# A change to a kernel

A Trainium2 kernel in Tile. Each change is traced through the code before it is run; then its result is given, and at the end why.

## The reference

~~~python
import numpy as np
import jax
import jax.numpy as jnp
def _softmax(x, axis=-1):
    return jax.nn.softmax(x, axis=axis)
def _gelu(x):
    return jax.nn.gelu(x, approximate=True)
def _silu(x):
    return jax.nn.silu(x)
def _sigmoid(x):
    return jax.nn.sigmoid(x)
def _layernorm(x, axis=-1, eps=1e-05):
    m = jnp.mean(x, axis=axis, keepdims=True)
    v = jnp.var(x, axis=axis, keepdims=True)
    return (x - m) / jnp.sqrt(v + eps)
def _scatter_add(tgt, idx, src, axis=0):
    return tgt.at[idx].add(src)
def _segment_sum(src, seg, n):
    return jax.ops.segment_sum(src, seg, n)
kernel_name = 'mk_seq_postln_d1_jaxref_r4_66ff6c'
def setup_inputs(seed: int=0):
    np.random.seed(seed)
    _w = jnp.asarray
    def _L0_attn_setup():
        import jax, jax.numpy as jnp
        import numpy as np
        HID = 512
        H = 16
        QLR = 384
        KVLR = 128
        DN = 128
        DR = 64
        DV = 128
        DQ = DN + DR
        B = 2
        S = 512
        THETA = 10000.0
        EPS = 1e-06
        def rms_norm(x, w, eps=EPS):
            x32 = x.astype(jnp.float32)
            var = jnp.mean(x32 * x32, axis=-1, keepdims=True)
            return (w * (x32 * jax.lax.rsqrt(var + eps))).astype(x.dtype)
        def rotate_half(x):
            x1, x2 = jnp.split(x, 2, axis=-1)
            return jnp.concatenate((-x2, x1), axis=-1)
        def rope_tables(seq_len, dim, base=THETA):
            inv_freq = 1.0 / base ** (jnp.arange(0, dim, 2, dtype=jnp.float32) / dim)
            t = jnp.arange(seq_len, dtype=jnp.float32)
            freqs = jnp.outer(t, inv_freq)
            emb = jnp.concatenate((freqs, freqs), -1)
            return (jnp.cos(emb), jnp.sin(emb))
        key = jax.random.key(seed)
        ks = jax.random.split(key, 8)
        sd = lambda fan_in: 1.0 / np.sqrt(fan_in)
        return {'hidden_states': jax.random.normal(ks[0], (B, S, HID), jnp.float32), 'w_qa': jax.random.normal(ks[1], (QLR, HID), jnp.float32) * sd(HID), 'q_a_ln_w': jnp.ones((QLR,), jnp.float32), 'w_qb': jax.random.normal(ks[2], (H * DQ, QLR), jnp.float32) * sd(QLR), 'w_kva': jax.random.normal(ks[3], (KVLR + DR, HID), jnp.float32) * sd(HID), 'kv_a_ln_w': jnp.ones((KVLR,), jnp.float32), 'w_kvb': jax.random.normal(ks[4], (H * (DN + DV), KVLR), jnp.float32) * sd(KVLR), 'w_o': jax.random.normal(ks[5], (HID, H * DV), jnp.float32) * sd(H * DV)}
    _L0_attn_in = _L0_attn_setup()
    def _L0_ffn_setup():
        import jax, jax.numpy as jnp
        import numpy as np
        key = jax.random.key(seed)
        k1, k2, k3, k4 = jax.random.split(key, 4)
        B, S, D_IN, D_OUT = (4, 1024, 512, 512)
        x = jax.random.normal(k1, (B, S, D_IN), dtype=jnp.float32)
        weight = jax.random.normal(k2, (D_OUT, D_IN), dtype=jnp.float32) * 0.02
        scale_weight = jax.random.uniform(k3, (D_OUT,), dtype=jnp.float32, minval=0.5, maxval=1.5)
        bias = jax.random.normal(k4, (D_OUT,), dtype=jnp.float32) * 0.02
        return {'x': x, 'weight': weight, 'scale_weight': scale_weight, 'bias': bias}
    _L0_ffn_in = _L0_ffn_setup()
    _d = {'L0_attn_hidden_states': _L0_attn_in['hidden_states'], 'L0_attn_w_qa': _L0_attn_in['w_qa'], 'L0_attn_q_a_ln_w': _L0_attn_in['q_a_ln_w'], 'L0_attn_w_qb': _L0_attn_in['w_qb'], 'L0_attn_w_kva': _L0_attn_in['w_kva'], 'L0_attn_kv_a_ln_w': _L0_attn_in['kv_a_ln_w'], 'L0_attn_w_kvb': _L0_attn_in['w_kvb'], 'L0_attn_w_o': _L0_attn_in['w_o'], 'L0_ffn_weight': _L0_ffn_in['weight'], 'L0_ffn_scale_weight': _L0_ffn_in['scale_weight'], 'L0_ffn_bias': _L0_ffn_in['bias']}
    _x0 = _d['L0_attn_hidden_states']
    _d['L0_attn_hidden_states'] = jax.random.normal(jax.random.fold_in(jax.random.key(seed), 1), (1, 2048, 512), dtype=_x0.dtype)
    del _x0
    return _d
def reference(L0_attn_hidden_states, L0_attn_w_qa, L0_attn_q_a_ln_w, L0_attn_w_qb, L0_attn_w_kva, L0_attn_kv_a_ln_w, L0_attn_w_kvb, L0_attn_w_o, L0_ffn_weight, L0_ffn_scale_weight, L0_ffn_bias):
    def _L0_attn_ref(hidden_states, w_qa, q_a_ln_w, w_qb, w_kva, kv_a_ln_w, w_kvb, w_o):
        import jax, jax.numpy as jnp
        import numpy as np
        HID = 512
        H = 16
        QLR = 384
        KVLR = 128
        DN = 128
        DR = 64
        DV = 128
        DQ = DN + DR
        B = 2
        S = 512
        THETA = 10000.0
        EPS = 1e-06
        def rms_norm(x, w, eps=EPS):
            x32 = x.astype(jnp.float32)
            var = jnp.mean(x32 * x32, axis=-1, keepdims=True)
            return (w * (x32 * jax.lax.rsqrt(var + eps))).astype(x.dtype)
        def rotate_half(x):
            x1, x2 = jnp.split(x, 2, axis=-1)
            return jnp.concatenate((-x2, x1), axis=-1)
        def rope_tables(seq_len, dim, base=THETA):
            inv_freq = 1.0 / base ** (jnp.arange(0, dim, 2, dtype=jnp.float32) / dim)
            t = jnp.arange(seq_len, dtype=jnp.float32)
            freqs = jnp.outer(t, inv_freq)
            emb = jnp.concatenate((freqs, freqs), -1)
            return (jnp.cos(emb), jnp.sin(emb))
        b, s, _ = hidden_states.shape
        scale = DQ ** (-0.5)
        cos, sin = rope_tables(s, DR)
        cq = rms_norm(hidden_states @ w_qa.T, q_a_ln_w)
        q = (cq @ w_qb.T).reshape(b, s, H, DQ).transpose(0, 2, 1, 3)
        q_nope, q_pe = (q[..., :DN], q[..., DN:])
        q_pe = q_pe * cos + rotate_half(q_pe) * sin
        ckv = hidden_states @ w_kva.T
        k_pe = ckv[..., KVLR:].reshape(b, s, 1, DR).transpose(0, 2, 1, 3)
        k_pe = k_pe * cos + rotate_half(k_pe) * sin
        ckv_l = rms_norm(ckv[..., :KVLR], kv_a_ln_w)
        kv = (ckv_l @ w_kvb.T).reshape(b, s, H, DN + DV).transpose(0, 2, 1, 3)
        k_nope, v = (kv[..., :DN], kv[..., DN:])
        q_full = jnp.concatenate([q_nope, q_pe], axis=-1)
        k_full = jnp.concatenate([k_nope, jnp.broadcast_to(k_pe, (b, H, s, DR))], axis=-1)
        scores = jnp.einsum('bhqd,bhkd->bhqk', q_full, k_full) * scale
        causal = jnp.triu(jnp.ones((s, s), dtype=bool), k=1)
        scores = jnp.where(causal, -jnp.inf, scores)
        attn = jax.nn.softmax(scores.astype(jnp.float32), axis=-1).astype(q_full.dtype)
        out = jnp.einsum('bhqk,bhkd->bhqd', attn, v)
        out = out.transpose(0, 2, 1, 3).reshape(b, s, H * DV)
        return out @ w_o.T
    def _L0_ffn_ref(x, weight, scale_weight, bias):
        import jax, jax.numpy as jnp
        import numpy as np
        w = weight * scale_weight[:, None]
        out = jnp.einsum('bsi,oi->bso', x, w) + bias
        return out
    x = L0_attn_hidden_states
    x = _layernorm(x + _L0_attn_ref(x, L0_attn_w_qa, L0_attn_q_a_ln_w, L0_attn_w_qb, L0_attn_w_kva, L0_attn_kv_a_ln_w, L0_attn_w_kvb, L0_attn_w_o), axis=-1)
    x = _layernorm(x + _L0_ffn_ref(x, L0_ffn_weight, L0_ffn_scale_weight, L0_ffn_bias), axis=-1)
    return x
_drawn_inputs = setup_inputs
def setup_inputs(seed=0):
    import zlib
    import numpy as np
    out = dict(_drawn_inputs(seed))
    spreads = {'L0_attn_q_a_ln_w': (1.0, 0.6), 'L0_attn_kv_a_ln_w': (1.0, 0.2)}
    factors = {'L0_ffn_bias': 3.389}
    for name, (base, spread) in spreads.items():
        noise = np.random.default_rng([zlib.crc32(name.encode()), seed]).standard_normal(out[name].shape)
        drawn = base * np.exp(spread * noise) if base else spread * noise
        out[name] = jnp.asarray(drawn.astype(out[name].dtype))
    for name, factor in factors.items():
        out[name] = (out[name] * factor).astype(out[name].dtype)
    return out
~~~

## The kernel

This version passes the check below.

~~~python
import math
from contextlib import ExitStack
import concourse.bass as bass
import concourse.tile as tile
from concourse import mybir
from concourse._compat import with_exitstack
from concourse.masks import make_identity
F16 = mybir.dt.float16
BF16 = mybir.dt.bfloat16
F32 = mybir.dt.float32
F32R = mybir.dt.float32r
AF = mybir.ActivationFunctionType
ALU = mybir.AluOpType
AX = mybir.AxisListType
PSUM = bass.MemoryType.PSUM
DRAM = bass.MemoryType.DRAM
P = 128
S = 2048
HID = 512
H = 16
LT = 3
KT = 4
NB = 4
QB = 512
NPAIR = H // 2
SM_SCALE = 192 ** -0.5
V_UP = 1024.0
P_UP = 16384.0
NEG = -1.0e30
def chunks(nk):
    if nk <= 512:
        return [[(0, max(nk, 256))]]
    if nk <= 1024:
        return [[(0, nk // 2), (nk // 2, nk // 2)]]
    if nk == 1152:
        return [[(0, 384), (384, 384)], [(768, 384)]]
    r = nk - 1024
    if r <= 512:
        return [[(0, 512), (512, 512)], [(1024, r)]]
    return [[(0, 512), (512, 512)], [(1024, r // 2), (1024 + r // 2, r // 2)]]
@with_exitstack
def mla_block(ctx: ExitStack, tc: tile.TileContext, a, out):
    nc = tc.nc
    dram = ctx.enter_context(tc.tile_pool(name="dram", bufs=1, space=DRAM))
    const = ctx.enter_context(tc.tile_pool(name="const", bufs=1))
    small = ctx.enter_context(tc.tile_pool(name="small", bufs=6))
    def move(queue, dst, src):
        queue.dma_start(dst.bitcast(F32), src.bitcast(F32))
    def split(ps, h, l, scale=None):
        if scale is None:
            nc.scalar.activation(h, ps, AF.Copy)
            nc.vector.tensor_tensor(l, ps, h.bitcast(F32), ALU.subtract)
        else:
            nc.scalar.activation(h, ps, AF.Copy, scale=scale)
            nc.vector.scalar_tensor_tensor(l, ps, scale, h.bitcast(F32), ALU.mult, ALU.subtract)
    cq_d = [dram.tile([P, 2, LT, QB], F32R, name=f"cq_d{b}") for b in range(NB)]
    wq_d = [dram.tile([P, 2, LT, 512], F32R, name=f"wq_d{g}") for g in range(4)]
    wpe_d = [dram.tile([P, 2, LT, 256], F32R, name=f"wpe_d{g}") for g in range(4)]
    wvo_d = [dram.tile([P, 2, 2, HID], F32R, name=f"wvo_d{p}") for p in range(NPAIR)]
    pe_d = [dram.tile([2, 2, P, QB], F32R, name=f"pe_d{g}") for g in range(2)]
    ot_d = [[dram.tile([P, 4, 256], F32, name=f"ot_d{b}_{p}") for p in range(NPAIR)] for b in range(NB)]
    ident = const.tile([P, P], F32, name="ident")
    make_identity(nc, ident)
    identb = const.tile([P, P], BF16, name="identb")
    nc.vector.tensor_copy(identb, ident)
    maskb = const.tile([P, P], BF16, name="maskb")
    nc.gpsimd.dma_start(maskb, a["mask"])
    ones = const.tile([P, 1], F32, name="ones")
    nhalf = const.tile([P, 4], F32, name="nhalf")
    nc.vector.memset(nhalf, -0.5)
    nc.scalar.activation(ones, nhalf[:, 0:1], AF.Copy, scale=-2.0)
    qln = const.tile([P, LT], F32, name="qln")
    nc.scalar.dma_start(qln, a["qln"])
    kvln = const.tile([P, 1], F32, name="kvln")
    nc.scalar.dma_start(kvln, a["kvln"])
    kvln_o = const.tile([P, 1], F32, name="kvln_o")
    nc.vector.tensor_scalar_mul(kvln_o, kvln, 1.0 / (V_UP * P_UP))
    rq = const.tile([P, S // P], F32, name="rq")
    ctx_kv = ctx.enter_context(ExitStack())
    kv = ctx_kv.enter_context(tc.tile_pool(name="kv", bufs=1))
    Kn = kv.tile([P, 2, S], F32R, name="Kn")
    Kp = kv.tile([P, 2, S], F32R, name="Kp")
    V = [kv.tile([P, 2, 4, P], F16, name=f"V{b}") for b in range(NB)]
    blk = ctx.enter_context(tc.tile_pool(name="blk", bufs=2, side="right"))
    ctx_p = ctx.enter_context(ExitStack())
    prj = ctx_p.enter_context(tc.tile_pool(name="prj", bufs=1, side="right"))
    psum = {}
    ctx_a = ctx.enter_context(ExitStack())
    psum["m"] = ctx_a.enter_context(tc.tile_pool(name="ps_m0", bufs=4, space=PSUM, side="right"))
    psum["s"] = ctx_a.enter_context(tc.tile_pool(name="ps_s0", bufs=2, space=PSUM))
    blk0 = ctx_a.enter_context(tc.tile_pool(name="blk0", bufs=2))
    pa = ctx_a.enter_context(tc.tile_pool(name="pa", bufs=1))
    pa2 = ctx_a.enter_context(tc.tile_pool(name="pa2", bufs=2))
    def split_tile(raw, n, name, step):
        h = pa.tile([P, KT, n], F32R, name=f"{name}_h")
        l = pa.tile([P, KT, n], F32R, name=f"{name}_l")
        for i in range(0, KT, step):
            split(raw[:, i : i + step], h[:, i : i + step], l[:, i : i + step])
        return h, l
    def weights_q(g, direct=None):
        if direct is None:
            wk = pa.tile([P, 4, P], F32, tag="wk", name=f"wk{g}")
            nc.scalar.dma_start(wk, a["wk"][:, 4 * g : 4 * g + 4])
        else:
            wk = direct[2]
        for lt in range(LT):
            sc = qln[:, lt : lt + 1]
            if direct is None:
                raw = pa2.tile([P, 256], F32, tag="wraw", name=f"rpe{g}_{lt}", bufs=3)
                nc.scalar.dma_start(raw, a["wpe"][:, lt, g])
            else:
                raw = direct[4][:, lt]
            if direct is None:
                to = pa2.tile([P, 2, 256], F32R, tag="st", name=f"wpst{g}_{lt}")
            else:
                to = direct[1][:, :, lt]
            split(raw, to[:, 0], to[:, 1], sc)
            move(nc.sync, wpe_d[g][:, :, lt], to)
        for lt in range(LT):
            sc = qln[:, lt : lt + 1]
            if direct is None:
                raw = pa2.tile([P, 4, P], F32, tag="wraw", name=f"wqb{g}_{lt}", bufs=3)
                nc.scalar.dma_start(raw, a["wqb"][g, :, lt])
            else:
                raw = direct[3][:, lt]
            ps = psum["m"].tile([P, 512], F32, tag="m", name=f"ps_wq{g}_{lt}")
            for j in range(4):
                nc.tensor.matmul(ps[:, j * P : (j + 1) * P], raw[:, j, :], wk[:, j, :], start=True, stop=True)
            st = pa2.tile([P, 2, 512], F32R, tag="st", name=f"wst{g}_{lt}")
            if direct is None:
                split(ps, st[:, 0], st[:, 1], sc)
                move(nc.sync, wq_d[g][:, :, lt], st)
            else:
                to = direct[0][:, :, lt]
                split(ps[:, :256], to[:, 0], to[:, 1], sc)
                split(ps[:, 256:], st[:, 0, 256:], st[:, 1, 256:], sc)
                move(nc.sync, wq_d[g][:, :, lt, :256], to)
                move(nc.sync, wq_d[g][:, :, lt, 256:], st[:, :, 256:])
            yield
    def weights_o(h, raw=None, pool=None):
        if raw is None:
            raw = load_o(h, pa, pa2, 3)
        wv, wo = raw
        ps = psum["m"].tile([P, 512], F32, tag="m", name=f"ps_wo{h}")
        nc.tensor.matmul(ps, wv, wo, start=True, stop=True)
        st = (pool or pa2).tile([P, 2, HID], F32R, tag="st", name=f"wost{h}", bufs=1 if pool else None)
        split(ps, st[:, 0], st[:, 1], kvln_o)
        move(nc.gpsimd if pool else nc.sync, wvo_d[h // 2][:, :, h % 2], st)
        yield
    def load_o(h, pool, pool2, bufs):
        wv = pool.tile([P, P], F32, tag="wv", name=f"wv{h}")
        wo = pool2.tile([P, HID], F32, tag="wraw", name=f"wo{h}", bufs=bufs)
        for t, k in ((wv, "wv"), (wo, "wo")):
            (nc.sync if pool is pa else nc.gpsimd).dma_start(t, a[k][:, h])
        return wv, wo
    def weights_later(pool):
        raw = None
        for h in range(H - 16, H + 1):
            nxt = load_o(h, pool, pool, 2) if h < H else None
            if raw:
                yield from weights_o(h - 1, raw, pool)
            raw = nxt
    def rsqrt(dst, ms, n, eps):
        t = small.tile([P, 4], F32, tag="rs", name="rs_t")
        nc.gpsimd.tensor_scalar_add(t[:, :n], ms, eps)
        nc.gpsimd.tensor_tensor(dst, t[:, :n], nhalf[:, :n], ALU.pow)
    def project_x(hb, wkv, wqa, direct=None, raws=None):
        b, o = hb // 2, (hb % 2) * 256
        half = slice(o, o + 256)
        xh = pa2.tile([P, KT, 256], F32R, tag="xh", name=f"xh{hb}")
        xl = pa2.tile([P, KT, 256], F32R, tag="xl", name=f"xl{hb}")
        for kt in range(0, KT, 2):
            if raws is None:
                xr = pa2.tile([P, 2, 256], F32, tag="wraw", name=f"xr{hb}_{kt}", bufs=3)
                nc.scalar.dma_start(xr, a["xT"][hb, :, kt : kt + 2])
            else:
                xr = raws[:, kt : kt + 2]
            split(xr, xh[:, kt : kt + 2], xl[:, kt : kt + 2])
        csk = pa.tile([P, 2, 2, 64], F32, tag="csk", name=f"csk{hb}")
        nc.scalar.dma_start(csk, a["csk"][hb])
        yield
        flip = []
        for i in range(2):
            ps = psum["m"].tile([P, 512], F32, tag="m", name=f"ps_kv{hb}_{i}")
            cols = slice(i * P, (i + 1) * P)
            n = 0
            for kt in range(KT):
                for x_, w_ in ((xh, wkv[0]), (xh, wkv[1]), (xl, wkv[0])):
                    nc.tensor.matmul(ps[:, :256], x_[:, kt, cols], w_[:, kt, :], start=n == 0, stop=n == 11)
                    n += 1
            junk = pa2.tile([P, P], F32, tag="junk", name="junk")
            ms = small.tile([P, 1], F32, tag="ms", name="ms")
            nc.scalar.activation(junk, ps[:, :P], AF.Square, scale=P ** -0.5, accum_out=ms)
            rot = pa2.tile([P, 2, 64], F32, tag="rot", name="rot")
            nc.vector.tensor_tensor(
                rot, ps[:, P:256].rearrange("p (a d) -> p a d", a=2), csk[:, i], ALU.mult
            )
            rk = small.tile([P, 2], F32, tag="rk", name="rk")
            rsqrt(rk[:, 0:1], ms, 1, 1e-6)
            nk = pa2.tile([P, P], F32, tag="nk", name="nk")
            nc.vector.tensor_scalar(nk, ps[:, :P], rk[:, 0:1], None, ALU.mult)
            kp = pa2.tile([P, 2, 64], F32, tag="kp", name="kp")
            for d in range(2):
                nc.gpsimd.tensor_tensor(kp[:, d, :], rot[:, 0, :], rot[:, 1, :], ALU.add)
            t = 2 * (hb % 2) + i
            vh, vl = V[b][:, 0, t, :], V[b][:, 1, t, :]
            nc.scalar.activation(vh, nk, AF.Copy, scale=V_UP)
            nc.vector.scalar_tensor_tensor(vl, nk, V_UP, vh, ALU.mult, ALU.subtract)
            flip.append((nk, kp))
            if i:
                query_norms()
            yield
        acc = pa2.tile([P, 256], F32, tag="acc", name=f"acc{hb}")
        for lt in range(LT):
            ps = psum["m"].tile([P, 512], F32, tag="m", name=f"ps_cq{hb}_{lt}")
            n = 0
            for kt in range(KT):
                for w_, x_ in ((wqa[0], xh), (wqa[0], xl), (wqa[1], xh)):
                    nc.tensor.matmul(
                        ps[:, :256], w_[:, kt, lt * P : (lt + 1) * P], x_[:, kt, :], start=n == 0, stop=n == 11
                    )
                    n += 1
            if direct is None:
                st = pa2.tile([P, 2, 256], F32R, tag="st", name=f"cqst{hb}_{lt}")
                split(ps[:, :256], st[:, 0], st[:, 1])
                move(nc.sync, cq_d[b][:, :, lt, half], st)
            else:
                split(ps[:, :256], direct[:, 0, lt, half], direct[:, 1, lt, half])
            sq = pa2.tile([P, 256], F32, tag="sq", name=f"sq{hb}_{lt}") if lt else acc
            nc.scalar.activation(sq, ps[:, :256], AF.Square, scale=(LT * P) ** -0.5)
            if lt:
                nc.gpsimd.tensor_tensor(acc, acc, sq, ALU.add)
            if lt == 1:
                pt = psum["m"].tile([P, 2, 2, P], F32, tag="m", name=f"ps_kt{hb}")
                for i, (nk, kp) in enumerate(flip):
                    nc.tensor.transpose(pt[:, 0, i, :], nk, ident)
                    nc.tensor.transpose(pt[:, 1, i, :], kp.rearrange("p a d -> p (a d)"), ident)
                cols = slice(hb * 256, (hb + 1) * 256)
                for k_, K in ((0, Kn), (1, Kp)):
                    split(pt[:, k_].rearrange("p a c -> p (a c)"), K[:, 0, cols], K[:, 1, cols])
            yield
        norms.append((hb, acc))
    norms = []
    def query_norms():
        while norms:
            hb, acc = norms.pop()
            ps = psum["m"].tile([P, 512], F32, tag="m", name=f"ps_rq{hb}")
            for t in range(2):
                nc.tensor.matmul(ps[:, t : t + 1], acc[:, t * P : (t + 1) * P], ones, start=True, stop=True)
            msq = small.tile([P, 2], F32, tag="msq", name="msq")
            nc.vector.tensor_copy(msq, ps[:, :2])
            rc = rq[:, 2 * hb : 2 * hb + 2]
            rsqrt(rc, msq, 2, 1e-6)
            nc.gpsimd.tensor_scalar_mul(rc, rc, SM_SCALE)
    state = {}
    def load_block(b):
        cq = prj.tile([P, 2, LT, QB], F32R, tag="cq", name=f"cq{b}")
        if b:
            move(nc.gpsimd, cq, cq_d[b])
        cs = prj.tile([P, 2, QB], F32, tag="cs", name=f"cs{b}")
        (nc.gpsimd if b else nc.sync).dma_start(cs, a["csq"][b])
        state["cq"], state["cs"] = cq, cs
    def project_pe(b, g, direct=None):
        w = prj.tile([P, 2, LT, 256], F32R, tag="wpe", name=f"wpe{b}_{g}") if direct is None else direct
        if direct is None:
            move(nc.gpsimd, w, wpe_d[g])
        cq, cs = state["cq"], state["cs"]
        prod = prj.tile([P, 2, 2, QB], F32, tag="prod", name=f"prod{b}_{g}")
        for x in range(2):
            ps = psum["m"].tile([P, QB], F32, tag="m", name=f"ps_pe{b}_{g}_{x}")
            n = 0
            for lt in range(LT):
                for i, k in ((0, 0), (0, 1), (1, 0)):
                    nc.tensor.matmul(
                        ps, w[:, i, lt, x * P : (x + 1) * P], cq[:, k, lt, :], start=n == 0, stop=n == 8
                    )
                    n += 1
            for k in range(2):
                nc.vector.tensor_tensor(prod[:, k, x, :], ps, cs[:, k ^ x, :], ALU.mult)
            yield
        rp, tp = prod[:, 0], prod[:, 1]
        eng = nc.vector if (b, g) == (0, 0) else nc.gpsimd
        eng.tensor_tensor(rp[:, 0, :], rp[:, 0, :], rp[:, 1, :], ALU.subtract)
        eng.tensor_tensor(rp[:, 1, :], tp[:, 0, :], tp[:, 1, :], ALU.add)
        ph = prj.tile([P, 2, QB], F32R, tag="ph", name=f"ph{b}_{g}")
        pl = tp.bitcast(F32R)
        nc.scalar.activation(ph, rp, AF.Copy)
        if b:
            nc.vector.tensor_tensor(pl, rp, ph.bitcast(F32), ALU.subtract)
        pe = blk.tile([P, 4, QB], F32R, tag="pe", name=f"pe{b}_{g}")
        if b == 0 or (b, g) == (1, 0):
            for j in range(4):
                q = slice(32 * j, 32 * j + 32)
                for x in range(2):
                    nc.scalar.activation(pe[32 * x : 32 * x + 32, j, :], rp[q, x, :], AF.Copy)
                    (nc.gpsimd if (b, g) == (0, 0) and j % 2 else nc.vector).tensor_tensor(
                        pe[64 + 32 * x : 96 + 32 * x, j, :], rp[q, x, :], ph[q, x, :].bitcast(F32), ALU.subtract
                    )
        else:
            for i, src in enumerate((ph, pl)):
                move(nc.gpsimd, pe_d[g % 2][i].rearrange("x p n -> p x n"), src)
            for i in range(2):
                for x in range(2):
                    r0 = 64 * i + 32 * x
                    move(
                        nc.gpsimd,
                        pe[r0 : r0 + 32],
                        pe_d[g % 2][i, x].rearrange("(j r) n -> r j n", j=4),
                    )
        state["pe", b, g] = pe
    def project_nope(b, p, direct=None):
        w = prj.tile([P, 2, LT, 256], F32R, tag="wq", name=f"wq{b}_{p}") if direct is None else direct
        c0 = (p % 2) * 256
        if direct is None:
            move(nc.gpsimd, w, wq_d[p // 2][:, :, :, c0 : c0 + 256])
        cq = state["cq"]
        qn = blk.tile([P, 2, 2, QB], F32R, tag="qn", name=f"qn{b}_{p}")
        for j in range(2):
            ps = psum["m"].tile([P, QB], F32, tag="m", name=f"ps_qn{b}_{p}_{j}")
            n = 0
            for lt in range(LT):
                for i, k in ((0, 0), (0, 1), (1, 0)):
                    nc.tensor.matmul(
                        ps, w[:, i, lt, j * P : (j + 1) * P], cq[:, k, lt, :], start=n == 0, stop=n == 8
                    )
                    n += 1
            split(ps, qn[:, 0, j, :], qn[:, 1, j, :], kvln)
            if j == 1:
                state["qn", b, p] = qn
            yield
    def project(b, p):
        if p == 0:
            load_block(b)
        if p % 2 == 0:
            yield from project_pe(b, p // 2)
        yield from project_nope(b, p)
    def score(ps, c0, w, b, p, j, qt, masked):
        qs = slice(qt * P, (qt + 1) * P)
        qn = state["qn", b, p]
        pe = state["pe", b, p // 2]
        qh, ql = qn[:, 0, j, qs], qn[:, 1, j, qs]
        qp = pe[:, 2 * (p % 2) + j, qs]
        ops = [(qh, Kn, 0), (qh, Kn, 1), (ql, Kn, 0), (qp, Kp, 0), (qp, Kp, 1)]
        n = 0
        for lhs, K, i in ops:
            nc.tensor.matmul(ps[:, :w], lhs, K[:, i, c0 : c0 + w], start=n == 0, stop=n == 4)
            if n == 1 and masked is not None and not (b and (b < 3 or j)):
                nc.tensor.matmul(ps[:, masked : masked + P], identb, maskb, start=False, stop=False)
            n += 1
        if masked is not None and (b and (b < 3 or j)):
            dg = ps[:, masked : masked + P]
            nc.vector.tensor_tensor(dg, dg, maskb, ALU.add)
    def head_scores(pool, b, p, j, qt, nk, prev):
        t = 4 * b + qt
        r = rq[:, t : t + 1]
        cks = chunks(nk)
        nt = len(cks)
        neg = small.tile([P, 2], F32, tag="neg", name="neg")
        tiles = []
        for ti, ck in enumerate(cks):
            if b == 2 and ti == 1:
                ps = psum["t"].tile([P, 1, 512], F32, tag="t", name=f"s{b}_{p}_{qt}_{j}_{ti}", bufs=2)
            else:
                ps = psum["s"].tile(
                    [P, 2, 512], F32, tag="s", name=f"s{b}_{p}_{qt}_{j}_{ti}", bufs=2 if b == 2 else 3
                )
            w = ck[0][1]
            for ci, (c0, w) in enumerate(ck):
                d = nk - P - c0
                score(ps[:, ci, :], c0, w, b, p, j, qt, d if 0 <= d < w else None)
            v = ps[:, : len(ck), :w]
            if ti == nt - 1 == 0:
                next(prev, None)
            nc.vector.tensor_reduce(neg[:, ti : ti + 1], v, axis=AX.XY, op=ALU.max, negate=True)
            tiles.append((v, ck[0][0], len(ck), w))
            if ti < nt - 1:
                next(prev, None)
                next(prev, None)
        bias = small.tile([P, 1], F32, tag="bias", name="bias")
        if nt == 1:
            nc.vector.tensor_scalar(bias, neg[:, 0:1], r, None, ALU.mult)
        else:
            nc.vector.tensor_scalar(bias, neg[:, 0:1], neg[:, 1:2], r, ALU.min, ALU.mult)
        for _ in prev:
            pass
        pr = pool.tile([P, nk], F32, tag="pr", name=f"pr{b}_{p}_{qt}_{j}")
        sums = small.tile([P, 2], F32, tag="sums", name="sums")
        for ti, (v, c0, n, w) in enumerate(tiles):
            nc.scalar.activation(
                pr[:, c0 : c0 + n * w].rearrange("p (a c) -> p a c", a=n),
                v,
                AF.Exp,
                bias=bias,
                scale=r,
                accum_out=sums[:, ti : ti + 1],
            )
        inv = small.tile([P, 1], F32, tag="inv", name="inv")
        if nt == 1:
            nc.vector.tensor_scalar(inv, sums[:, 0:1], 1.0 / P_UP, None, ALU.mult)
        else:
            nc.vector.tensor_scalar(inv, sums[:, 0:1], sums[:, 1:2], 1.0 / P_UP, ALU.add, ALU.mult)
        nc.vector.reciprocal(inv, inv)
        return pr, inv
    def head_probs(pool, b, p, j, qt, nk, PT, pr, inv):
        hl = pool.tile([P, 2, nk], F16, tag="hl", name=f"hl{b}_{p}_{qt}_{j}")
        step = nk if nk <= 1024 else nk // 2
        cuts = [slice(c, c + step) for c in range(0, nk, step)]
        for c in cuts:
            nc.scalar.activation(hl[:, 0, c], pr[:, c], AF.Copy, scale=inv)
        yield
        for c in cuts:
            nc.vector.scalar_tensor_tensor(hl[:, 1, c], pr[:, c], inv, hl[:, 0, c], ALU.mult, ALU.subtract)
            if c != cuts[-1]:
                yield
        n2 = 2 * nk
        nc.sync.dma_start_transpose(
            PT[:, j * n2 : (j + 1) * n2].rearrange("p (k q) -> p k q", q=P), hl.rearrange("p a c -> p (a c)")
        )
    def pair_scores(pool, b, p, qt, nk):
        t = 4 * b + qt
        r = rq[:, t : t + 1]
        w = max(nk, 256)
        ps = psum["s"].tile([P, 2, 512], F32, tag="s", name=f"s{b}_{p}_{qt}")
        for j in range(2):
            score(ps[:, j, :], 0, w, b, p, j, qt, nk - P)
        neg = small.tile([P, 2], F32, tag="neg", name="neg")
        nc.vector.tensor_reduce(neg, ps[:, :, :nk], axis=AX.X, op=ALU.max, negate=True)
        bias = small.tile([P, 2], F32, tag="bias", name="bias")
        nc.vector.tensor_scalar(bias, neg, r, None, ALU.mult)
        pr = pool.tile([P, 2, nk], F32, tag="pr", name=f"pr{b}_{p}_{qt}")
        sums = small.tile([P, 2], F32, tag="sums", name="sums")
        for j in range(2):
            nc.scalar.activation(
                pr[:, j, :], ps[:, j, :nk], AF.Exp, bias=bias[:, j : j + 1], scale=r, accum_out=sums[:, j : j + 1]
            )
        inv = small.tile([P, 2], F32, tag="inv", name="inv")
        nc.vector.tensor_scalar(inv, sums, 1.0 / P_UP, None, ALU.mult)
        nc.vector.reciprocal(inv, inv)
        return pr, inv
    def pair_probs(pool, b, p, qt, nk, PT, pr, inv):
        hl = pool.tile([P, 2, 2, nk], F16, tag="hl", name=f"hl{b}_{p}_{qt}")
        for j in range(2):
            iv = inv[:, j : j + 1]
            nc.scalar.activation(hl[:, j, 0, :], pr[:, j, :], AF.Copy, scale=iv)
            nc.vector.scalar_tensor_tensor(hl[:, j, 1, :], pr[:, j, :], iv, hl[:, j, 0, :], ALU.mult, ALU.subtract)
        nc.sync.dma_start_transpose(
            PT[:, : 4 * nk].rearrange("p (k q) -> p k q", q=P), hl.rearrange("p j a c -> p (j a c)")
        )
        yield
    def values(b, p, qt, nk, PT):
        kts = nk // P
        v = PT[:, : 4 * nk].rearrange("p (j a k q) -> p j a k q", j=2, a=2, k=kts)
        ps = psum["m"].tile([P, 512], F32, tag="m", name=f"o{b}_{p}_{qt}")
        n = 0
        for k in range(kts):
            if k == kts // 2:
                yield
            vt = V[k // 4]
            for i, l in ((0, 0), (0, 1), (1, 0)):
                nc.tensor.matmul(
                    ps[:, :256], vt[:, i, k % 4, :], v[:, :, l, k, :], start=n == 0, stop=n == 3 * kts - 1
                )
                n += 1
        ot = blk.tile([P, 256], F32, tag="ot", name=f"ot{b}_{p}_{qt}")
        nc.scalar.activation(ot, ps[:, :256], AF.Copy)
        nc.gpsimd.dma_start(ot_d[b][p][:, qt, :], ot)
        yield
    fillers = []
    def fill(n=1):
        while n > 0 and fillers:
            try:
                next(fillers[0])
                n -= 1
            except StopIteration:
                fillers.pop(0)
    def drain():
        while fillers:
            fill()
    wkv_r = blk.tile([P, KT, 256], F32, tag="pe", name="wkv_r")
    wqa_r = blk.tile([P, KT, LT * P], F32, tag="pe", name="wqa_r")
    x_r = [blk.tile([P, KT, 256], F32, tag="qn", name=f"x_r{hb}") for hb in range(2)]
    wqb_r = prj.tile([P, LT, 4, P], F32, tag="prod", name="wqb_r")
    wpe_r = prj.tile([P, LT, 256], F32, tag="ph", name="wpe_r")
    wk0 = pa.tile([P, 4, P], F32, tag="wk", name="wk0")
    for kt in range(0, KT, 2):
        nc.sync.dma_start(x_r[0][:, kt : kt + 2], a["xT"][0, :, kt : kt + 2])
        nc.sync.dma_start(wkv_r[:, kt : kt + 2], a["wkv"][:, kt : kt + 2])
    for kt in range(0, KT, 2):
        nc.sync.dma_start(wqa_r[:, kt : kt + 2], a["wqa"][:, kt : kt + 2])
    nc.sync.dma_start(x_r[1], a["xT"][1])
    nc.sync.dma_start(wk0, a["wk"][:, 0:4])
    nc.sync.dma_start(wqb_r, a["wqb"][0])
    nc.sync.dma_start(wpe_r, a["wpe"][:, :, 0])
    load_block(0)
    wpe0 = prj.tile([P, 2, LT, 256], F32R, tag="wpe", name="wpe0_0")
    wq0 = prj.tile([P, 2, LT, 256], F32R, tag="wq", name="wq0_0")
    wkv = split_tile(wkv_r, 256, "wkv", 2)
    wqa = split_tile(wqa_r, LT * P, "wqa", 1)
    for hb in range(2):
        for _ in project_x(hb, wkv, wqa, state["cq"], x_r[hb]):
            pass
    for _ in weights_q(0, (wq0, wpe0, wk0, wqb_r, wpe_r)):
        pass
    query_norms()
    for _ in project_nope(0, 0, wq0):
        pass
    for _ in project_pe(0, 0, wpe0):
        pass
    for _ in weights_q(1):
        pass
    def rest_of_x():
        for i in range(2, 8):
            yield from project_x(i, wkv, wqa)
        query_norms()
    def rest_of_w():
        for g in range(2, 4):
            yield from weights_q(g)
        for h in range(H - 16):
            yield from weights_o(h)
    held = []
    side = [rest_of_x(), rest_of_w()]
    probs, vals = [], []
    def flush():
        while probs:
            for _ in probs.pop():
                pass
    def units(pool, ring, b):
        lag = min(ring.shape[1] // (2048 * (b + 1)) - 1, 3)
        for p in range(NPAIR):
            if p + 1 < NPAIR:
                fillers.append(project(b, p + 1))
            elif b + 1 < NB:
                fillers.append(project(b + 1, 0))
            if b == NB - 1 and p == NPAIR - 1:
                ctx_p.close()
                state["pcr"] = ctx.enter_context(tc.tile_pool(name="pcr", bufs=2, side="right", reuse_waits="tile"))
            for qt in range(4):
                nk = (4 * b + qt + 1) * P
                if (b, p, qt) == (0, NPAIR - 1, 3):
                    s0, PT = -4 * nk, prj.tile([P, 4 * nk], F16, tag="prod", name="carry")
                else:
                    s0 = room(2048 * (b + 1), ring.shape[1])
                    PT = ring[:, s0 : s0 + 4 * nk]
                vg = values(b, p, qt, nk, PT)
                if nk <= 512:
                    pi = pair_scores(pool, b, p, qt, nk)
                    flush()
                    probs.append(pair_probs(pool, b, p, qt, nk, PT, *pi))
                    fill()
                    next(side[0], None)
                    if p < 2 and qt > 1 or p >= 2:
                        next(side[1], None)
                    if qt % 2:
                        next(side[0], None)
                    run_values(lag)
                    run_values(lag)
                else:
                    for j in range(2):
                        prev = probs.pop() if probs else iter(())
                        pi = head_scores(pool, b, p, j, qt, nk, prev)
                        probs.append(head_probs(pool, b, p, j, qt, nk, PT, *pi))
                        if b == 2 and j == 0 and qt % 2:
                            next(side[0], None)
                        if j != (b == 1 and p < 7) or qt == 0 and (b == 1 and p < 7 or b == 2 and p > 0):
                            fill()
                        run_values(lag)
                vals.append([vg, 0, s0, s0 + 4 * nk])
            drain()
    def half_values():
        next(vals[0][0])
        vals[0][1] += 1
        if vals[0][1] == 2:
            vals.pop(0)
    def run_values(depth):
        for _ in range(1 + len(vals) - depth):
            half_values()
    def room(n, size):
        while True:
            for c in range(0, size - n + 1, n):
                if all(c + n <= v[2] or c >= v[3] for v in vals):
                    return c
            if len(vals) == 1:
                flush()
            half_values()
    def finish():
        flush()
        while vals:
            half_values()
    ring0 = pa.tile([P, 3 * 2048], F16, name="ring0")
    units(blk0, ring0, 0)
    for g in side + [weights_o(H - 16 + i, w) for i, w in enumerate(held)]:
        for _ in g:
            pass
    flush()
    while len(vals) > 1:
        half_values()
    ctx_a.close()
    ctx_m = ctx.enter_context(ExitStack())
    psum["m"] = ctx_m.enter_context(tc.tile_pool(name="ps_m", bufs=2, space=PSUM, side="right", reuse_waits="tile"))
    blk13 = ctx_m.enter_context(tc.tile_pool(name="blk13", bufs=2, reuse_waits="tile"))
    ring = blk13.tile([P, 12 * 2048], F16, name="ring", bufs=1)
    side[:] = [weights_later(blk13)]
    with tc.manual_schedule(engines={mybir.EngineType.PE}):
        for b in range(1, NB):
            with ExitStack() as ctx_s:
                for k in ("t", "s") if b == 2 else "s":
                    psum[k] = ctx_s.enter_context(
                        tc.tile_pool(name=f"ps_{k}{b}", bufs=1, space=PSUM, reuse_waits="tile")
                    )
                units(blk13, ring, b)
    pcr = state["pcr"]
    wvo = [pcr.tile([P, 2, 2, HID], F32R, name=f"wvo{p}", bufs=1) for p in range(2)]
    for p in range(2):
        move(nc.gpsimd, wvo[p], wvo_d[p])
    ps_a = ctx.enter_context(tc.tile_pool(name="ps_a", bufs=4, space=PSUM, reuse_waits="tile"))
    finish()
    ctx_m.close()
    ctx_kv.close()
    ps_f = ctx.enter_context(tc.tile_pool(name="ps_f", bufs=2, space=PSUM, reuse_waits="tile"))
    pc = ctx.enter_context(tc.tile_pool(name="pc", bufs=1, reuse_waits="tile"))
    wvo += [pc.tile([P, 2, 2, HID], F32R, name=f"wvo{p}") for p in range(2, 6)]
    for p in range(2, 6):
        move(nc.gpsimd, wvo[p], wvo_d[p])
    fsc = pc.tile([P, HID], F32, name="fsc")
    nc.gpsimd.dma_start(fsc, a["fsc"].partition_broadcast(P))
    fb = pc.tile([P, HID], F32, name="fb")
    nc.gpsimd.dma_start(fb, a["fb"].partition_broadcast(P))
    fw = pc.tile([P, 2, KT, HID], F32R, name="fw")
    ohl = [[pc.tile([P, 4, 256], F32R, name=f"ohl{p}_{i}") for i in range(2)] for p in range(4)]
    wvo += [pc.tile([P, 2, 2, HID], F32R, name=f"wvo{p}") for p in range(6, NPAIR)]
    for p in range(6, NPAIR):
        move(nc.gpsimd, wvo[p], wvo_d[p])
    def load_fw(kt):
        raw = pc.tile([P, HID], F32, tag="xb", name=f"fraw{kt}", bufs=2)
        nc.scalar.dma_start(raw, a["fw"][:, kt])
        nc.vector.tensor_tensor(raw, raw, fsc, ALU.mult)
        split(raw, fw[:, 0, kt, :], fw[:, 1, kt, :])
    def layer_norm(dst, src):
        st = small.tile([P, 6], F32, tag="bn", name="bn")
        nc.vector.bn_stats(st, src)
        mv = small.tile([P, 2], F32, tag="mv", name="mv")
        nc.vector.bn_aggr(mv, st)
        r = small.tile([P, 1], F32, tag="lnr", name="lnr")
        rsqrt(r, mv[:, 1:2], 1, 1e-5)
        nc.vector.tensor_scalar(dst, src, mv[:, 0:1], r, ALU.subtract, ALU.mult)
    def latent(b, p, last):
        o = pcr.tile([P, 4, 256], F32, tag="o", name=f"o{b}_{p}")
        nc.sync.dma_start(o, ot_d[b][p])
        if last and p >= 4:
            oh, ol = ohl[p - 4]
        else:
            oh = pcr.tile([P, 4, 256], F32R, tag="oh", name=f"oh{b}_{p}")
            ol = pcr.tile([P, 4, 256], F32R, tag="ol", name=f"ol{b}_{p}")
        split(o, oh, ol)
        return oh, ol
    def accumulate(acc, p, t, oh, ol):
        for j in range(2):
            c = slice(j * P, (j + 1) * P)
            for n, (l, i) in enumerate(((oh, 0), (oh, 1), (ol, 0))):
                nc.tensor.matmul(
                    acc,
                    l[:, t, c],
                    wvo[p][:, i, j, :],
                    start=p == 0 and j == 0 and n == 0,
                    stop=p == NPAIR - 1 and j == 1 and n == 2,
                )
    def residual(b, t, acc):
        x = pc.tile([P, HID], F32, tag="x", name=f"x{b}_{t}", bufs=4)
        nc.sync.dma_start(x, a["x"][4 * b + t])
        nc.vector.tensor_tensor(x, acc, x, ALU.add)
        return x
    def first_norm(b, t, x):
        x1 = pc.tile([P, HID], F32, tag="x1", name=f"x1_{b}_{t}", bufs=4)
        layer_norm(x1, x)
        return x1
    def ffn(t, x1):
        pt = ps_f.tile([P, KT, P], F32, tag="tp", name=f"tp{t}")
        for kt in range(KT):
            nc.tensor.transpose(pt[:, kt, :], x1[:, kt * P : (kt + 1) * P], ident)
        xt = pc.tile([P, 2, KT, P], F32R, tag="xt", name=f"xt{t}", bufs=2)
        split(pt, xt[:, 0], xt[:, 1])
        xb = pc.tile([P, HID], F32, tag="xb", name=f"xb{t}", bufs=2)
        nc.gpsimd.tensor_tensor(xb, x1, fb, ALU.add)
        yield 1
        ps = ps_f.tile([P, HID], F32, tag="ff", name=f"ff{t}")
        n = 0
        for kt in range(KT):
            for l, i in ((0, 0), (0, 1), (1, 0)):
                nc.tensor.matmul(ps, xt[:, l, kt, :], fw[:, i, kt, :], start=n == 0, stop=n == 11)
                n += 1
        nc.vector.tensor_tensor(xb, ps, xb, ALU.add)
        layer_norm(xb, xb)
        nc.sync.dma_start(out[0, t * P : (t + 1) * P, :], xb)
    late = []
    def advance(n=1):
        for _ in range(n):
            if late and next(late[0], None) is None:
                late.pop(0)
    ET = mybir.EngineType
    CUT = 2
    with tc.manual_schedule(engines={ET.PE}):
        order = [(b, p) for b in range(NB) for p in range(NPAIR)]
        cuts = {order[0]: latent(0, 0, False)}
        for b in range(NB):
            last = b == NB - 1
            accs = [ps_a.tile([P, HID], F32, tag="acc", name=f"acc{b}_{t}") for t in range(4)]
            for p in range(CUT if last else NPAIR):
                nxt = order[NPAIR * b + p + 1]
                cuts[nxt] = latent(*nxt, nxt[0] == NB - 1)
                for t in range(4):
                    accumulate(accs[t], p, t, *cuts[b, p])
                    if (p, t) in ((1, 2), (2, 0), (2, 2), (3, 0), (3, 2), (4, 0), (4, 2), (5, 0)):
                        advance()
                if b == 0 and p >= 4:
                    load_fw(p - 4)
            if last:
                for p in range(CUT + 1, NPAIR):
                    cuts[b, p] = latent(b, p, True)
            if not last:
                xs = [residual(b, t, accs[t]) for t in range(4)]
                late += [ffn(4 * b + t, first_norm(b, t, xs[t])) for t in range(4)]
                continue
            for t in range(4):
                for i, p in enumerate(range(CUT, NPAIR)):
                    accumulate(accs[t], p, t, *cuts[b, p])
                    advance(((2, 0, 0, 1, 1, 0), (1, 1, 0, 1, 1, 0), (1, 0, 1, 0, 1, 0), (0, 0, 0, 0, 1, 0))[t][i])
                late.append(ffn(4 * b + t, first_norm(b, t, residual(b, t, accs[t]))))
        while late:
            advance()
def _layout(i):
    import numpy as np
    x = np.asarray(i["L0_attn_hidden_states"])[0]
    wqa = np.asarray(i["L0_attn_w_qa"])
    wqb = np.asarray(i["L0_attn_w_qb"]).reshape(H, 192, LT * P)
    wkva = np.asarray(i["L0_attn_w_kva"])
    wkvb = np.asarray(i["L0_attn_w_kvb"]).reshape(H, 256, P)
    wo = np.asarray(i["L0_attn_w_o"])
    d = {}
    d["x"] = x.reshape(S // P, P, HID)
    d["xT"] = x.T.reshape(KT, P, 2 * NB, 256).transpose(2, 1, 0, 3)
    pe = wkva[P:]
    w = np.concatenate([wkva[:P], pe, pe[32:], pe[:32]], 0)
    d["wkv"] = w.T.reshape(KT, P, 256).transpose(1, 0, 2)
    d["wqa"] = wqa.T.reshape(KT, P, LT * P).transpose(1, 0, 2)
    d["qln"] = np.asarray(i["L0_attn_q_a_ln_w"]).reshape(LT, P).T
    d["kvln"] = np.asarray(i["L0_attn_kv_a_ln_w"]).reshape(P, 1)
    d["wqb"] = wqb[:, :P].reshape(4, 4, P, LT, P).transpose(0, 2, 3, 1, 4)
    wpe = wqb[:, P:].reshape(4, 4, 2, 32, LT, P)
    d["wpe"] = wpe.transpose(5, 4, 0, 2, 1, 3).reshape(P, LT, 4, 256)
    d["wk"] = wkvb[:, :P].transpose(1, 0, 2)
    d["wv"] = wkvb[:, P:].transpose(1, 0, 2)
    d["wo"] = wo.T.reshape(H, P, HID).transpose(1, 0, 2)
    d["fw"] = np.asarray(i["L0_ffn_weight"]).T.reshape(KT, P, HID).transpose(1, 0, 2)
    d["fsc"] = np.asarray(i["L0_ffn_scale_weight"])
    d["fb"] = np.asarray(i["L0_ffn_bias"])
    f32 = np.float32
    power = (10000.0 ** (np.arange(0, 64, 2) / 64)).astype(f32)
    freqs = np.outer(np.arange(S, dtype=f32), f32(1) / power).astype(f32)
    cos = np.cos(freqs.astype(np.float64)).astype(f32)
    sin = np.sin(freqs.astype(np.float64)).astype(f32)
    csq = np.stack([np.tile(cos.T, (4, 1)), np.tile(sin.T, (4, 1))], 1)
    d["csq"] = csq.reshape(P, 2, NB, QB).transpose(2, 0, 1, 3)
    csk = np.stack([np.concatenate([cos, cos], 1), np.concatenate([-sin, sin], 1)], 1)
    d["csk"] = csk.reshape(2 * NB, 2, P, 2, 64).transpose(0, 2, 1, 3, 4)
    d["mask"] = np.triu(np.full((P, P), NEG, f32), 1)
    return {k: np.ascontiguousarray(v) for k, v in d.items()}
def kernel(**inputs):
    import concourse.bacc as bacc
    from concourse.bass_utils import run_bass_kernel_spmd
    arrays = _layout(inputs)
    nc = bacc.Bacc("TRN2", target_bir_lowering=False, num_devices=1)
    args = {
        k: nc.dram_tensor(f"in_{k}_dram", v.shape, mybir.dt.from_np(v.dtype), kind="ExternalInput").ap()
        for k, v in arrays.items()
    }
    out = nc.dram_tensor("out_0_dram", (1, S, HID), F32, kind="ExternalOutput").ap()
    with tile.TileContext(nc, schedule_with_timeline_sim=True) as tc:
        mla_block(tc, args, out)
    r = run_bass_kernel_spmd(nc, [{f"in_{k}_dram": v for k, v in arrays.items()}], core_ids=[0])
    return r.results[0]["out_0_dram"]
~~~

## The check

Each version is built for the chip and then run in the instruction-level simulator with its race detector on. The run must end, and the outputs must be finite and agree with the reference within bounds. A version can fail by a data race, a semaphore race, a deadlock, NaN or inf, wrong values, a read of memory that it has not written, or a refusal by the build. The simulator fills memory that was never written with NaN and refuses most reads of bytes that still belong to an earlier tile. Tile gives a tile its slot at its first write; tiles of one tag take their slots in the order in which the code first writes them, while other ready work may be reordered; a deadlock over slots is found when the kernel is built.

## Change 1, to the kernel above

~~~diff
--- before.py
+++ after.py
@@ -548,9 +548,9 @@
                     probs.append(pair_probs(pool, b, p, qt, nk, PT, *pi))
                     fill()
                     next(side[0], None)
-                    if p < 2 and qt > 1 or p >= 2:
+                    if p and qt == 3:
                         next(side[1], None)
-                    if qt % 2:
+                    if p > 0 and qt or qt == 3:
                         next(side[0], None)
                     run_values(lag)
                     run_values(lag)
~~~

### Trace

1. The diff has two hunks, both inside `units`, in the `nk <= 512` branch, which only b=0 takes.
   - `if p < 2 and qt > 1 or p >= 2` becomes `if p and qt == 3`. It paces `next(side[1], None)`, i.e. `rest_of_w`, which writes `wpe_d[2..3]` and `wq_d[2..3]` and uses tags wk, wraw, st and PSUM tag m.
   - `if qt % 2` becomes `if p > 0 and qt or qt == 3`. It paces the extra `next(side[0], None)`, i.e. `rest_of_x`, which writes `cq_d[1..3]`, Kn, Kp, V and rq.
   - Shapes, tags and engines are unchanged.

2. Steps held by `rest_of_w`: `weights_q(g)` has one `yield`, at the end of the second `lt` loop, so each group has 3 steps.
   - The first step runs the whole wpe loop (three `move(nc.sync, wpe_d[g][:, :, lt], to)`) plus lt=0 of wq.
   - Step 2 writes `wq_d[g][:, :, 1]` and step 3 writes `wq_d[g][:, :, 2]`.
   - Group 2 takes steps 1–3 and group 3 takes steps 4–6. `weights_o` is skipped because `range(H - 16)` is empty.

3. Pace of `side[1]` before: p=0 gives 2 (qt 2, 3), p=1 gives 2, and p=2 gives 4. All 6 steps are finished at p=2, qt=1.
   After: p=0 gives none, and each p from 1 on gives one, at qt=3. Step 1 comes at p=1, step 2 at p=2, step 3 at p=3, step 4 at p=4, step 5 at p=5 and step 6 at p=6, each at qt=3.

4. Who reads these buffers? At p, `fillers.append(project(b, p + 1))`; each qt then makes one `fill()`, which precedes the `side[1]` call. `drain()` ends each p, so the list holds one filler.
   - For p=0, 1 and 2 the fillers are project(0,1), (0,2) and (0,3), which read `wq_d[0]`, `wq_d[1]` and `wpe_d[1]`. Those were written before `units` by `weights_q(0, ...)` and `weights_q(1)`. They close.
   - At p=3 the filler is project(0,4). It is even, so `project_pe(0, 2)` runs first, reading `wpe_d[2]` at qt=0. Step 1 wrote it at p=1, qt=3. That closes too.

5. Does `wq_d[2]` hold all its bytes when project(0,4) reads it?
   - `project_pe` yields once per x, so the qt=0 fill stops after x=0 and the qt=1 fill stops after x=1.
   - The qt=2 fill finishes `project_pe` and enters `project_nope(0, 4)`. With `direct is None` it issues `move(nc.gpsimd, w, wq_d[p // 2][:, :, :, c0 : c0 + 256])`, which covers all three lt of `wq_d[2]`, columns 0–255.
   - Steps done by then are 1 and 2, so lt=0 and lt=1 are written. The lt=2 store belongs to step 3, at p=3, qt=3, traced after the read.
   - Tile draws dependencies from traced order, so that store becomes a later write waiting on the read; it does not feed it. `wq_d[2]` is its own DRAM tile with bufs=1, and no earlier code writes its lt=2 third.
   - The load therefore fetches never-written bytes. If the load went through, they would enter the w tile and the `n == 6..8` matmuls of `ps_qn0_4_0`. No line closes this.

6. The same question for group 3: project(0,6) is consumed at p=5.
   - `wpe_d[3]` at qt=0 was written by step 4 at p=4, qt=3, so it closes.
   - `wq_d[3]` at qt=2 has only step 4 done: lt=1 and lt=2 are both missing. This is a second occurrence of the fault.

7. Second hunk: `project_x` yields 1 + 2 + 3 = 6 times, so 6 half-blocks hold 36 steps.
   - Old pace: 6 per p. New pace: p=0 gives 1+1+1+2 = 5, and p ≥ 1 gives 1+2+2+2 = 7.
   - Totals are 5, 12, 19, 26, 33 and 40 after p=0..5, so the generator ends during p=5.
   - The first reader is `load_block(1)`, pulled at p=7, qt=0, reading `cq_d[1]`, which hb=2 and hb=3 (12 steps) write by the end of p=1. Block 0 scores read only columns below 512 of Kn and Kp, written by hb=0 and 1 before `units`. This hunk closes.

8. Tags under the new interleaving: wraw (3 slots), st (2) and m (4) are each consumed within the same generator step, and a step allocates and uses its tiles in traced order. xh, xl, nk, kp and acc are touched only by `side[0]`, whose own order is unchanged. No slot cycle appears in the printed lines.

9. Weighing: the read of `wq_d[2][:, :, 2]` before its store is fixed by traced order, so it holds on every schedule. The `wq_d[3]` read follows later. NaN is a consequence of the same read. The forecast is a failure by a read of never-written DRAM, with NaN as the other name under which it could be met.

Verdict before the run: it reads memory that it has not written, or goes out of bounds (chance of passing: 3 in 100).

### Result

The version produced NaN or inf.

~~~text
NonfiniteError: wq_d2_69 has 65536 nan elements, 33.33333333333333%
~~~

## Trying a fix

Step 5 found this: `wq_d2_69` is `wq_d[2]`. The read slice holds 128·2·3·256 = 196608 elements, and its lt=2 third is the 65536 NaN. The repair must supply three steps before p=3, qt=2; the pace also mends step 6's `wq_d[3]` read.

~~~diff
--- before.py
+++ after.py
@@ -549,5 +549,5 @@
                     fill()
                     next(side[0], None)
-                    if p and qt == 3:
+                    if p and qt % 2:
                         next(side[1], None)
                     if p > 0 and qt or qt == 3:
~~~

`rest_of_w` now advances twice per p from p=1. Group 2 ends at p=2, qt=1, before the reads of p=3; group 3 ends at p=3, qt=3, before those of p=5. The faster pace of `rest_of_x` stays. Tile shapes and buffer counts do not change. The remaining risk is a slot cycle among wraw, st and m in the new interleaving, which looks small because each step uses up its tiles in order. Chance of passing: 92 in 100.

The patched version passed the check.

The run confirms that both reads close and that the faster `rest_of_x` pace passes (not run on a chip). The patch cures the fault and gives up part of the slowdown: two steps of `rest_of_w` per p from p=1. By count, `if qt == 1:` on the same line would also do. "each step uses up its tiles in order" is false for tag m: `values` holds its `ps` across a yield.

## Why change 1 failed

The rule comes from the code and the stated behaviour of Tile: dependencies follow traced order, so a store traced later cannot feed the load. Before the change all six steps of `rest_of_w` were traced by p=2, qt=1, ahead of both loads. A chip would be harmed too (not run): the load would fetch whatever DRAM held, possibly finite and wrong.

The trace in hindsight. The forecast was right about the cause and the buffer; step 9 put "a read of never-written DRAM" first and NaN second, while the run reported it as NaN in the load's source. Step 5 decided it. Two slips did not bear on the forecast: step 1's two hunks are two changed lines in one hunk, and step 8 is wrong that tag m is always consumed within one generator step, since `values` keeps its `ps` open across the yield at `k == kts // 2`. The counts hold: side[1] steps at p=1 to p=6, side[0] totals 5 to 40 against 36, and `wq_d[3]` with only lt=0 stored when it is loaded at p=5, qt=2.

The second fault of step 6 is absent from the patched version, where `rest_of_w` ends at p=3. A deadlock over slots is found at the build, and the failing version was built and ran, so step 8's conclusion of no slot cycle stands. The first result did not settle step 7's `rest_of_x` pace; the patched version keeps that pace and passed, as step 7 concluded.

To carry over. When a change slows a generator that fills a DRAM buffer in several steps, count its steps against the point at which the consumer first loads from the buffer, and check the last piece that the load reads, not only the first.
